# A change to a kernel

A Trainium2 kernel in Tile. Each change is traced through the code before it is run; then its result is given, and at the end why.

## The inputs

From the reference program:

~~~python
kernel_name = 'mk_gnn_preln_d1_gnn_r8_e49cb8'
_drawn_inputs = setup_inputs
def setup_inputs(seed: int=0):
    np.random.seed(seed)
    _w = jnp.asarray
    def _rec_inputs():
        import jax
        import jax.numpy as jnp
        _gk = jax.random.key(seed)
        x = -0.0003713 + 1 * jax.random.normal(jax.random.fold_in(_gk, 1), (6250, 256), jnp.float32)
        src = jax.random.randint(jax.random.fold_in(_gk, 2), (100000,), 0, 6250, jnp.int32)
        dst = jax.random.randint(jax.random.fold_in(_gk, 3), (100000,), 0, 6250, jnp.int32)
        _o = jnp.argsort(dst, stable=True)
        src = src[_o]
        dst = dst[_o]
        return (x, src, dst)
    x, src, dst = _rec_inputs()
    def _L0_gnn_setup():
        import jax, jax.numpy as jnp
        import numpy as np
        N = 6250
        E = 100000
        C = 256
        NOUT = 64
        NL = 4
        def _glorot(key, shape):
            fan_in, fan_out = (shape[-2], shape[-1])
            lim = np.sqrt(6.0 / (fan_in + fan_out)).astype(np.float32)
            return jax.random.uniform(key, shape, jnp.float32, -lim, lim)
        key = jax.random.key(seed)
        ks = jax.random.split(key, 16)
        inp = {'x': jax.random.normal(ks[0], (N, C), jnp.float32), 'src': jax.random.randint(ks[1], (E,), 0, N, jnp.int32), 'dst': jax.random.randint(ks[2], (E,), 0, N, jnp.int32), 'W1s': _glorot(ks[3], (NL - 1, C, C)), 'b1s': jax.random.normal(ks[4], (NL - 1, C), jnp.float32) * 0.01, 'W2s': _glorot(ks[5], (NL - 1, C, C)), 'b2s': jax.random.normal(ks[6], (NL - 1, C), jnp.float32) * 0.01, 'W3s': _glorot(ks[7], (NL - 1, C, C)), 'b3s': jax.random.normal(ks[8], (NL - 1, C), jnp.float32) * 0.01, 'cW1': _glorot(ks[9], (C, C)), 'cb1': jax.random.normal(ks[10], (C,), jnp.float32) * 0.01, 'cW2': _glorot(ks[11], (C, NOUT)), 'cb2': jax.random.normal(ks[12], (NOUT,), jnp.float32) * 0.01, 'cW3': _glorot(ks[13], (NOUT, C)), 'cb3': jax.random.normal(ks[14], (C,), jnp.float32) * 0.01}
        return inp
    _L0_gnn_all = _L0_gnn_setup()
    _L0_gnn_in = {k: v for k, v in _L0_gnn_all.items() if k in ('W1s', 'b1s', 'W2s', 'b2s', 'W3s', 'b3s', 'cW1', 'cb1', 'cW2', 'cb2', 'cW3', 'cb3')}
    del _L0_gnn_all
    return {'x': x, 'src': src, 'dst': dst, 'L0_gnn_W1s': _L0_gnn_in['W1s'], 'L0_gnn_b1s': _L0_gnn_in['b1s'], 'L0_gnn_W2s': _L0_gnn_in['W2s'], 'L0_gnn_b2s': _L0_gnn_in['b2s'], 'L0_gnn_W3s': _L0_gnn_in['W3s'], 'L0_gnn_b3s': _L0_gnn_in['b3s'], 'L0_gnn_cW1': _L0_gnn_in['cW1'], 'L0_gnn_cb1': _L0_gnn_in['cb1'], 'L0_gnn_cW2': _L0_gnn_in['cW2'], 'L0_gnn_cb2': _L0_gnn_in['cb2'], 'L0_gnn_cW3': _L0_gnn_in['cW3'], 'L0_gnn_cb3': _L0_gnn_in['cb3']}
def setup_inputs(seed=0):
    import zlib
    import numpy as np
    out = dict(_drawn_inputs(seed))
    spreads = {}
    factors = {'x': 36.531,
     'L0_gnn_b1s': 64.0,
     'L0_gnn_b2s': 39.015,
     'L0_gnn_b3s': 29.823,
     'L0_gnn_cb1': 200.0,
     'L0_gnn_cb2': 200.0,
     'L0_gnn_cb3': 200.0}
    for name, (base, spread) in spreads.items():
        noise = np.random.default_rng([zlib.crc32(name.encode()), seed]).standard_normal(out[name].shape)
        drawn = base * np.exp(spread * noise) if base else spread * noise
        out[name] = jnp.asarray(drawn.astype(out[name].dtype))
    for name, factor in factors.items():
        out[name] = (out[name] * factor).astype(out[name].dtype)
    return out
~~~

## The kernel

This version passes the check below. Parts that the changes do not touch are left out, as marked.

~~~python
from contextlib import ExitStack
import concourse.bass as bass
import concourse.tile as tile
from concourse import mybir
from concourse.masks import make_identity
from concourse._compat import with_exitstack
F32 = mybir.dt.float32
I32 = mybir.dt.int32
U8 = mybir.dt.uint8
F32R = mybir.dt.float32r
BF16 = mybir.dt.bfloat16
AF = mybir.ActivationFunctionType
OP = mybir.AluOpType
PSUM = bass.MemoryType.PSUM
DRAM = bass.MemoryType.DRAM
P = 128
# ... lines 17 to 36 left out
):
    nc = tc.nc
    N, C = x.shape
    (E,) = src.shape
    NLAYER = W1s.shape[0]
    NOUT = cW2.shape[1]
    EPS = 1e-5
    KC = C // P
    NT = -(-N // P)
    LAST = N - (NT - 1) * P
    EC = -(-E // P)
    NB = NT + 1
# ... lines 49 to 52 left out
    GN = 4
    groups = [(t, min(GN, NT - t)) for t in range(0, NT, GN)]
    const = ctx.enter_context(tc.tile_pool(name="const", bufs=1))
    dram = ctx.enter_context(tc.tile_pool(name="dram", bufs=1, space=DRAM))
    ident = const.tile([P, P], F32, name="ident")
    make_identity(nc, ident)
    iota_lo = const.tile([P, P], F32, name="iota_lo")
    nc.gpsimd.iota(iota_lo, pattern=[[1, P]], base=0, channel_multiplier=0,
                   allow_small_or_imprecise_dtypes=True)
# ... lines 62 to 69 left out
    slots = dram.tile([P * NSLOT, 1], I32, name="slots")
# ... lines 71 to 107 left out
    with tc.tile_pool(name="prep", bufs=1) as prep, tc.tile_pool(
        name="norm", bufs=2
    ) as norm, tc.tile_pool(
        name="prep_ps", bufs=2, space=PSUM
    ) as pps, tc.tile_pool(name="prep_ps1", bufs=1, space=PSUM) as pps1:
# ... lines 113 to 133 left out
        hi = prep.tile([P, EC], F32, name="hi")
# ... lines 135 to 145 left out
        nc.gpsimd.iota(before_i, pattern=[[1, P]], base=0, channel_multiplier=-1)
        before = prep.tile([P, P], F32, name="before")
        nc.vector.tensor_scalar(before, before_i, 0.0, None, op0=OP.is_gt)
        iota_t = prep.tile([P, NSLOT], F32, name="iota_t")
        nc.gpsimd.iota(iota_t, pattern=[[1, NSLOT]], base=0, channel_multiplier=0,
                       allow_small_or_imprecise_dtypes=True)
# ... lines 152 to 161 left out
        tiles = prep.tile([P, NB], F32, name="tiles")
# ... lines 163 to 165 left out
        base = prep.tile([P, NB], F32, name="base")
# ... lines 167 to 169 left out
        nc.tensor.matmul(prior, before, cnt, start=True, stop=True)
# ... lines 171 to 180 left out
        first = prep.tile([P, 1], F32, name="first")
# ... lines 182 to 192 left out
        for b in range(NB):
            run = pps.tile([P, EC], F32, name="run")
# ... lines 195 to 197 left out
        slot = prep.tile([P, EC], I32, name="slot")
        nc.vector.tensor_copy(slot, rank)
        lane = prep.tile([P, EC], I32, name="lane")
        nc.vector.tensor_scalar(lane, slot, P - 1, None, op0=OP.bitwise_and)
        nc.vector.tensor_scalar(slot, slot, 7, None, op0=OP.arith_shift_right)
        addr = prep.tile([P, EC], I32, name="addr")
        nc.vector.scalar_tensor_tensor(addr, lane, float(NSLOT), slot, op0=OP.mult, op1=OP.add)
        scatters = []
        for c in range(EC):
            st = nc.gpsimd.indirect_dma_start(
                out=slots[:, :],
                out_offset=bass.IndirectOffsetOnAxis(ap=addr[:, c:c + 1], axis=0),
                in_=packed[:, c:c + 1],
                in_offset=None,
            )
            tc.declare_no_dep(st.ins, group="scatter", reason="each edge has a slot of its own")
# ... lines 214 to 216 left out
        held = prep.tile([P, NSLOT], I32, name="held")
# ... lines 218 to 224 left out
        nc.vector.tensor_scalar(idx, held, 7, None, op0=OP.arith_shift_right)
        held_lo = prep.tile([P, NSLOT], I32, name="held_lo")
        nc.vector.tensor_scalar(held_lo, held, P - 1, None, op0=OP.bitwise_and)
# ... lines 228 to 234 left out
    def load_b(name, ap):
# ... lines 236 to 238 left out
        with nc.allow_non_contiguous_dma(reason="a bias, by partition"):
            nc.scalar.dma_start(out=t, in_=ap.rearrange("(k p) -> p k", p=p))
        return t
    def load_bcast(name, ap):
        t = wpool.tile([P, C], F32, name=name)
        nc.scalar.dma_start(out=t, in_=bass.AP(tensor=ap.tensor, offset=ap.offset,
# ... lines 245 to 247 left out
    for l in range(NLAYER):
# ... lines 249 to 259 left out
    hots = ctx.enter_context(tc.tile_pool(name="hots", bufs=AHEAD + 4))
    ps_e = ctx.enter_context(tc.tile_pool(name="ps_e", bufs=3, space=PSUM))
    ps_m = ctx.enter_context(tc.tile_pool(name="ps_m", bufs=5, space=PSUM))
    def aggregate(table):
        rows, hot, at = {}, {}, {}
        def ready(j):
            rows[j] = gath.tile([P, C], F32, name="rows")
            nc.gpsimd.indirect_dma_start(
                out=rows[j], out_offset=None, in_=table[:, :],
                in_offset=bass.IndirectOffsetOnAxis(ap=idx[:, j:j + 1], axis=0),
# ... lines 270 to 272 left out
        with tc.manual_schedule(engines={mybir.EngineType.DVE}):
            for j in range(AHEAD):
                ready(j)
            for j in range(NTILE):
                if j % GR == 0:
                    _, at = nc.values_load_multi_w_load_instructions(
# ... lines 279 to 285 left out
                dest = acc[:, bass.ds(at[j % GR], C)]
                nc.vector.tensor_tensor(dest, dest, sums, OP.add)
    def dense(hin, k, w, b, m, width, name):
# ... lines 289 to 291 left out
        for i in range(mc):
            ps = ps_m.tile([P, GN * P], F32, name="ps")
            for c in range(k):
                nc.tensor.matmul(ps[:mp, :width], w[:, c, i * P:i * P + mp], hin[:, c, :width],
                                 start=(c == 0), stop=(c == k - 1))
            nc.scalar.activation(ht[:mp, i, :width], ps[:mp, :width], AF.Relu, bias=b[:mp, i:i + 1])
        return ht
    def mlp(weights, mid, table):
        w1, b1, w2, b2, w3, b3 = weights
        for t0, n in groups:
            width = n * P
            ht = work.tile([P, KC, GN * P], F32, name="ht")
            for c in range(KC):
                ps = ps_m.tile([P, GN * P], F32, name="ps")
                for i in range(n):
                    nc.tensor.transpose(ps[:, i * P:(i + 1) * P],
                                        acc3[:, t0 + i, c * P:(c + 1) * P], ident)
                nc.vector.tensor_copy(ht[:, c, :width], ps[:, :width])
            h1 = dense(ht, KC, w1, b1, C, width, "h1")
            h2 = dense(h1, KC, w2, b2, mid, width, "h2")
            if table is None:
                xt = load_x(work, t0, n)
                nc.gpsimd.tensor_tensor(xt[:, :n, :], xt[:, :n, :],
                                        b3[:, None, :].to_broadcast([P, n, C]), OP.add)
                o = work.tile([P, GN, C], F32, name="o")
            for i in range(0, n, 2):
                m = min(2, n - i)
                ps = ps_m.tile([P, 2, C], F32, name="ps")
                for q in range(m):
                    cols = slice((i + q) * P, (i + q + 1) * P)
                    if table is None:
                        nc.tensor.matmul(ps[:, q, :], h2[:mid, 0, cols], w3, start=True, stop=True)
                    else:
                        for c in range(KC):
                            nc.tensor.matmul(ps[:, q, :], h2[:, c, cols], w3[:, c, :],
                                             start=(c == 0), stop=(c == KC - 1))
                if table is None:
                    nc.vector.tensor_tensor(o[:, i:i + m, :], ps[:, :m, :], xt[:, i:i + m, :], OP.add)
                else:
                    nc.vector.tensor_tensor(acc3[:, t0 + i:t0 + i + m, :], ps[:, :m, :],
                                            b3[:, None, :].to_broadcast([P, m, C]), OP.add)
# ... lines 333 to 336 left out
    for l in range(NLAYER):
        aggregate(tables[l])
        mlp(layers[l], C, tables[l + 1])
    aggregate(tables[NLAYER])
    mlp(head, NOUT, None)
@with_exitstack
def sorted_edges(
# ... lines 344 to 347 left out
    src: bass.AP,
    dst: bass.AP,
# ... lines 350 to 362 left out
):
    nc = tc.nc
    N, C = x.shape
    (E,) = src.shape
    NLAYER = W1s.shape[0]
    NOUT = cW2.shape[1]
    EPS = 1e-5
    KC = C // P
    NT = -(-N // P)
    LAST = N - (NT - 1) * P
    GD = 4
    NSUB = 2 * NT
    GSUB = 64 // GD
    HW = NT * GD
    W = 512
    AHEAD = 3
    BATCH = 4
    Q = P // 4
    TS = 9
    T = 2 * TS
    CUT = (3, 5)
    ROUNDS = [(3, 3), (4, 4), (0, 5), (1, 6), (2, 7), (None, 8)]
    EB = -(-E // P)
    NEAR = 11 * P
    EC = 892
    FULL = 112
    assert NSUB < P and FULL * EC < E <= FULL * EC + EC + 1
    gone = [(0, 4), (4, 4), (8, 4), (12, 4), (16, 3), (44, 4), (48, 1)]
    panels = [(19, 3), (22, 4), (26, 4), (30, 4), (34, 3), (37, 3), (40, 4), (44, 4)]
    S0 = 2 * panels[0][0]
    assert gone[-2] == panels[-1] and sorted(
        b + i for b, n in gone[:-2] + gone[-1:] + panels for i in range(n)) == list(range(NT))
    NQ = len(gone)
    PW = 4 * T
    left = [T * sum(n for _, n in gone[:q]) for q in range(NQ + 1)]
    const = ctx.enter_context(tc.tile_pool(name="const", bufs=1))
    dram = ctx.enter_context(tc.tile_pool(name="dram", bufs=1, space=DRAM))
    ps_g = ctx.enter_context(tc.tile_pool(name="ps_g", bufs=1, space=PSUM))
    ps_m = ctx.enter_context(tc.tile_pool(name="ps_m", bufs=2, space=PSUM))
    XY = const.tile([P, NT, 2 * C], F32R, name="XY")
    ident = const.tile([P, P], F32, name="ident")
    ident_r = const.tile([P, P], F32R, name="ident_r")
    clT = const.tile([P, 2, GSUB, NSUB - S0], BF16, name="clT")
    cT, loT = clT[:, 0], clT[:, 1]
    idx = const.tile([P, left[NQ]], I32, name="idx")
    rel = const.tile([P, left[NQ]], F32, name="rel")
    colf = const.tile([P, P], F32, name="colf")
# ... lines 410 to 412 left out
    tables = [dram.tile([N, C], F32, name=f"table{l}") for l in range(NLAYER + 1)]
    w31d = [dram.tile([P, (KC + 1) * C], F32, name=f"w31_{l}") for l in range(NLAYER)]
    mats = [dram.tile([P, n, NT * P], U8, name=f"mat{p}") for p, (_, n) in enumerate(panels)]
    def rows_io(ap, t0, n, sb, load):
        whole = n if t0 + n < NT or LAST == P else n - 1
        if whole:
            d = ap[t0 * P:(t0 + whole) * P, :].rearrange("(t p) c -> p t c", p=P)
            s = sb[:, :whole, :]
            nc.sync.dma_start(out=s if load else d, in_=d if load else s)
        if whole < n:
            for r0, r1 in ((0, LAST // 16 * 16), (LAST // 16 * 16, LAST)):
                d = ap[(t0 + whole) * P + r0:(t0 + whole) * P + r1, :]
                s = sb[r0:r1, whole, :]
                nc.sync.dma_start(out=s if load else d, in_=d if load else s)
# ... lines 427 to 431 left out
    def load_biases(pool):
        R = 3 * NLAYER + 2
# ... lines 434 to 441 left out
        bias = const.tile([P, KC, R], F32, name="bias")
        def turn():
            ps = ps_m.tile([P, W], F32, name="ps")
            for k in range(KC):
                nc.tensor.transpose(ps[:, k * R:(k + 1) * R], rows[:, k * P:(k + 1) * P],
                                    ident[:R, :R])
            nc.scalar.copy(bias, ps[:, :KC * R].rearrange("p (k r) -> p k r", k=KC))
        n = NLAYER + 1
        return turn, ([bias[:, :, l] for l in range(n)],
                      [bias[:, :, n + l] for l in range(NLAYER)] + [bias[:, :, R - 1]],
                      [bias[:, :, n + NLAYER + l] for l in range(NLAYER)])
    def fused(pool, w3_aps, w1_aps):
        loaded = []
        def load(l):
            if l < NLAYER:
                loaded.append((load_w("w3", w3_aps[l], pool, nc.scalar, bufs=2),
                               load_w("w1n", w1_aps[l], pool, nc.scalar, bufs=2)))
        load(0)
        load(1)
        yield
        for l in range(NLAYER):
            w3, w1 = loaded[l]
            w3t = pool.tile([P, KC, C], F32, name="w3t", bufs=1)
            for k in range(KC):
                ps = ps_m.tile([P, W], F32, name="ps")
                for i in range(KC):
                    nc.tensor.transpose(ps[:, i * P:(i + 1) * P], w3[:, i, k * P:(k + 1) * P],
                                        ident)
                nc.scalar.copy(w3t[:, k, :], ps[:, :C])
            b3b = pool.tile([P, KC, P], F32, name="b3b", bufs=1)
            nc.gpsimd.tensor_copy(b3b, b3[l][:, :, None].to_broadcast([P, KC, P]))
            yield
            w = pool.tile([P, KC + 1, C], F32, name="w31", bufs=1)
            for i in range(KC + 1):
                ps = ps_m.tile([P, W], F32, name="ps")
                for k in range(KC):
                    left = w3t[:, k, i * P:(i + 1) * P] if i < KC else b3b[:, k, :]
                    nc.tensor.matmul(ps[:, :C], left, w1[:, k, :], start=(k == 0),
                                     stop=(k == KC - 1))
                nc.scalar.copy(w[:, i, :], ps[:, :C])
# ... lines 482 to 500 stand in the diff
        ones = pool.tile([P, P], F32, name="ones", bufs=1)
        nc.vector.memset(ones, 1.0)
        edge = pool.tile([P, GSUB + 1], F32, name="edge", bufs=1)
        nc.gpsimd.iota(edge, pattern=[[-GD, GSUB + 1]], base=0, channel_multiplier=0,
                       allow_small_or_imprecise_dtypes=True)
        nc.gpsimd.tensor_scalar(edge, edge, 0.5, None, op0=OP.add)
        firsts = pool.tile([1, EB], F32, name="near", bufs=1)
        nc.vector.tensor_copy(firsts, firsts_i)
        half = pool.tile([P, 2], F32, name="half", bufs=1)
        junk = pool.tile([P, NEAR], BF16, name="junk", bufs=1)
        for h in range(2):
            e0, e1 = h * (EB // 2), EB // 2 if h == 0 else EB
            ps = ps_m.tile([P, W], F32, name="ps")
            nc.tensor.matmul(ps[:NSUB, :e1 - e0], ones[0:1, :NSUB], firsts[:, e0:e1],
                             start=True, stop=True)
            nc.vector.tensor_scalar(junk[:NSUB, e0:e1], ps[:NSUB, :e1 - e0], low[:NSUB, 0:1], None,
                                    op0=OP.is_lt, op1=OP.add, accum_out=half[:NSUB, h:h + 1])
        at = pool.tile([P, 1], F32, name="at_f", bufs=1)
        nc.vector.tensor_tensor(at[:NSUB], half[:NSUB, 0:1], half[:NSUB, 1:2], OP.add)
        nc.vector.tensor_scalar(at[:NSUB], at[:NSUB], -1.0, float(P), op0=OP.add, op1=OP.mult)
# ... lines 521 to 531 stand in the diff
            nc.gpsimd.iota(place_i[:, q, :], pattern=[[1, PW]], base=T * b, channel_multiplier=-TS)
# ... lines 533 to 569 stand in the diff
        nc.vector.tensor_copy(both[:NSUB, 0:1], first[:NSUB, 0:1])
        nc.vector.tensor_copy(both[:NSUB, 1:2], low[:NSUB])
        nc.vector.tensor_scalar(some[:NSUB], place_i[:NSUB], float(TS - 1), None, op0=OP.is_le)
        nc.vector.scalar_tensor_tensor(sel[:NSUB], place_i[:NSUB], 0.0, some[:NSUB],
                                       op0=OP.is_ge, op1=OP.mult)
        ps = ps_m.tile([P, W], F32, name="ps")
        for q in range(NQ):
            nc.tensor.matmul(ps[:PW, 2 * q:2 * q + 2], sel[:NSUB, q, :], both[:NSUB, :],
                             start=True, stop=True)
        spread = pool.tile([P, NQ, 2], F32, name="spread", bufs=1)
        nc.vector.tensor_copy(spread[:PW], ps[:PW, :2 * NQ].rearrange("p (q t) -> p q t", t=2))
        part = pool.tile([P, NQ], F32, name="part", bufs=1)
        nc.vector.scalar_tensor_tensor(part[:PW], spread[:PW, :, 1], float(-T), spread[:PW, :, 0],
                                       op0=OP.mult, op1=OP.add)
        for q, (b, _) in enumerate(gone):
            nc.vector.tensor_scalar(part[:PW, q:q + 1], part[:PW, q:q + 1], place[:PW, 0:1],
                                    float(T * P * b), op0=OP.add, op1=OP.add)
        skip = pool.tile([P, NQ], F32, name="skip", bufs=1)
        nc.vector.tensor_scalar(skip[:PW], part[:PW], float(E - P), None, op0=OP.min)
        from_i = pool.tile([P, NQ], I32, name="from_i", bufs=1)
        nc.vector.tensor_copy(from_i[:PW], skip[:PW])
        nc.vector.tensor_tensor(skip[:PW], part[:PW], skip[:PW], OP.subtract)
        base = pool.tile([P, NQ], F32, name="base", bufs=1)
        nc.vector.tensor_scalar(base[:PW], spread[:PW, :, 1], -1.0, None, op0=OP.add)
        gds = pool.tile([P, 2, NQ, P], I32, name="near_i", bufs=1)
        gd, gs = gds[:, 0], gds[:, 1]
        for q, (_, n) in enumerate(gone):
            for w, e in ((gd, dst), (gs, src)):
                nc.gpsimd.indirect_dma_start(
                    out=w[:n * T, q, :], out_offset=None, in_=e.rearrange("(o e) -> o e", o=1),
                    in_offset=bass.IndirectOffsetOnAxis(ap=from_i[:n * T, q:q + 1], axis=1),
                )
# ... lines 602 to 634 stand in the diff
                                    op0=OP.subtract)
            nc.vector.scalar_tensor_tensor(fd[:n * T, q, :], colf[:n * T], skip[:n * T, q:q + 1],
                                           fd[:n * T, q, :], op0=OP.is_ge, op1=OP.mult)
            nc.scalar.copy(fs[:n * T, q, :], gs[:n * T, q, :])
        for t, o in ((fd, rel), (fs, idx)):
            ps = ps_m.tile([P, W], F32, name="ps")
            for q, (_, n) in enumerate(gone):
                nc.tensor.transpose(ps[:, left[q]:left[q + 1]], t[:n * T, q, :],
                                    ident[:n * T, :n * T])
            if o is rel:
                nc.vector.tensor_scalar(o, ps[:, :left[NQ]], -1.0, None, op0=OP.add)
# ... lines 646 to 658 stand in the diff
        nc.vector.tensor_scalar(wrong[:NSUB, 2:3], less[:NSUB, GSUB:], float(NEAR), None,
                                op0=OP.is_ge)
        nc.vector.scalar_tensor_tensor(wrong[:NSUB, 2:3], first[:NSUB, GSUB:], float(E),
                                       wrong[:NSUB, 2:3], op0=OP.is_lt, op1=OP.mult)
        nc.vector.tensor_scalar(size[:NSUB, 0:1], less[:NSUB, GSUB:], less[:NSUB, 0:1],
                                float(TS * P), op0=OP.subtract, op1=OP.is_gt)
        nc.vector.tensor_scalar(size[:NSUB, 1:2], less[:NSUB, Q // GD:Q // GD + 1],
                                less[:NSUB, 0:1], float(CUT[1] * P), op0=OP.subtract, op1=OP.is_gt)
        nc.vector.tensor_scalar(size[:NSUB, 2:3], less[:NSUB, Q // GD:Q // GD + 1],
                                less[:NSUB, 0:1], float(CUT[0] * P), op0=OP.subtract, op1=OP.is_lt)
        nc.vector.tensor_reduce(wrong[:NSUB, 3:4], size[:NSUB, 0:3], axis=mybir.AxisListType.X,
                                op=OP.max)
        bad = ps_m.tile([P, W], F32, name="ps")
        nc.tensor.matmul(bad[:1, :4], ones[:, 0:1], wrong, start=True, stop=True)
        total = pool.tile([1, 1], F32, name="total", bufs=1)
        nc.vector.tensor_reduce(total, bad[:1, :4], axis=mybir.AxisListType.X, op=OP.add)
        nc.vector.tensor_scalar(good, total, 0.0, None, op0=OP.is_equal)
        yield
    def normed(pool, ps_t, ps_z):
        G = 6
        w1 = load_w("w1_0", W1s[0], pool, nc.scalar, bufs=1)
        mv = pool.tile([P, NT, nc.vector.BN_AGGR_DIM], F32, name="mv", bufs=1)
        rstd = pool.tile([P, NT], F32, name="rstd", bufs=1)
        shift = pool.tile([P, NT], F32, name="shift", bufs=1)
        xs, h, ht, zp, zs = {}, {}, {}, {}, {}
        pairs = [(i, min(2, NT - i)) for i in range(0, NT, 2)]
        def load(t0):
            n = min(G, NT - t0)
            xs[t0] = pool.tile([P, G, C], F32, name="xs", bufs=4)
            if t0 + n == NT and LAST < P:
                nc.gpsimd.memset(xs[t0][:, n - 1, :], 0.0)
            rows_io(x, t0, n, xs[t0], True)
        def moments(s):
            i0, n = pairs[s]
            for i in range(i0, i0 + n):
                stats = pool.tile([P, nc.vector.BN_STATS_DIM], F32, name="stats", bufs=4)
                nc.vector.bn_stats(stats, xs[i // G * G][:, i % G, :])
                nc.vector.bn_aggr(mv[:, i, :], stats)
            if (i0 + n) % G == 0 or i0 + n == NT:
                t0 = (i0 + n - 1) // G * G
                std = pool.tile([P, G], F32, name="std", bufs=2)
                m = i0 + n - t0
                nc.scalar.activation(std[:, :m], mv[:, t0:t0 + m, 1], AF.Sqrt, bias=eps)
                nc.vector.reciprocal(rstd[:, t0:t0 + m], std[:, :m])
                nc.vector.scalar_tensor_tensor(shift[:, t0:t0 + m], mv[:, t0:t0 + m, 0], -1.0,
                                               rstd[:, t0:t0 + m], op0=OP.mult, op1=OP.mult)
        def scale(s):
            i0, n = pairs[s]
            h[s] = pool.tile([P, 2, C], F32, name="h", bufs=2)
            for i in range(i0, i0 + n):
                nc.scalar.activation(h[s][:, i - i0, :], xs[i // G * G][:, i % G, :], AF.Relu,
                                     bias=shift[:, i:i + 1], scale=rstd[:, i:i + 1])
        def turn(s):
            n = pairs[s][1]
            hs = h.pop(s)
            pt = ps_t.tile([P, W], F32, name="agg")
            for c in range(KC):
                for i in range(n):
                    nc.tensor.transpose(pt[:, (c * 2 + i) * P:(c * 2 + i + 1) * P],
                                        hs[:, i, c * P:(c + 1) * P], ident)
            ht[s] = pool.tile([P, KC, 2 * P], F32, name="ht", bufs=2)
            nc.scalar.copy(ht[s][:, :, :n * P],
                           pt.rearrange("p (c n) -> p c n", c=KC)[:, :, :n * P])
        def times(s):
            n = pairs[s][1]
            t = ht.pop(s)
            zp[s] = ps_z.tile([P, W], F32, name="bp")
            for i in range(n):
                for c in range(KC):
                    nc.tensor.matmul(zp[s][:, i * C:(i + 1) * C], t[:, c, i * P:(i + 1) * P],
                                     w1[:, c, :], start=(c == 0), stop=(c == KC - 1))
        def high(s):
# ... lines 731 to 737 stand in the diff
            nc.vector.tensor_tensor(XY[:, i0:i0 + n, C:],
                                    zp.pop(s)[:, :n * C].rearrange("p (i c) -> p i c", c=C),
                                    XY[:, i0:i0 + n, :C].bitcast(F32), OP.subtract)
        def keep(s):
            i0, n = pairs[s]
            rows_io(tables[0], i0, n, zs.pop(s), False)
        for t0 in range(0, 4 * G, G):
            load(t0)
        yield
        for s in range(G):
# ... lines 748 to 759 stand in the diff
            name="ps_t", bufs=2, space=PSUM
        ) as ps_t, tc.tile_pool(name="ps_z", bufs=2, space=PSUM) as ps_z:
            looked = look(prep)
            next(looked)
            rows = normed(prep, ps_t, ps_z)
            next(rows)
            make_identity(nc, ident)
            nc.vector.tensor_copy(ident_r, ident)
            nc.vector.memset(eps, EPS)
            turn_biases, (b1, b2, b3) = load_biases(prep)
            ahead_w = fused(prep, [W3s[l] for l in range(NLAYER)],
                            [W1s[l + 1] for l in range(NLAYER - 1)] + [cW1])
            next(ahead_w)
            next(looked)
            for t, n, b in ((cols, HW, 1), (lanes, P, 0), (colf, P, 0)):
                nc.gpsimd.iota(t, pattern=[[1, n]], base=b, channel_multiplier=0,
                               allow_small_or_imprecise_dtypes=True)
# ... lines 777 to 788 stand in the diff
        work = ctx.enter_context(tc.tile_pool(name="work", bufs=1))
        mat = {}
        weights = {}
        def load_weights(l):
            w2 = load_w("w2", W2s[l] if l < NLAYER else cW2, work, nc.sync)
            if l < NLAYER:
                w3 = work.tile([P, KC + 1, C], F32, name="w3")
                nc.sync.dma_start(out=w3.rearrange("p k c -> p (k c)"), in_=w31d[l])
            else:
                w3 = late.tile([NOUT, C], F32, name="cw3", bufs=1)
                nc.sync.dma_start(out=w3, in_=cW3)
                row = late.tile([P, C], F32, name="cb3r", bufs=1)
                nc.sync.dma_start(out=row, in_=bass.AP(tensor=cb3.tensor, offset=cb3.offset,
                                                       ap=[[0, P], [1, C]]))
                w3 = (w3, row)
            weights[l] = w2, w3
        batches = [(p, s, q0) for p, (b0, n) in enumerate(panels)
                   for s in range(2 * b0, 2 * (b0 + n)) for q0 in range(0, GSUB, BATCH)]
        hot = {}
        pairs = {}
        def pair(hots, k):
            if k < len(batches):
                s = batches[k][1]
                pairs[s] = hots.tile([P, 2, GSUB, 2], BF16, name="pairs", bufs=3)
                nc.scalar.copy(pairs[s], clT[:, :, :, s - S0, None].to_broadcast([P, 2, GSUB, 2]))
        def one_hot(o, values, which, n):
            shape = [P, BATCH, n // 2, 2]
            nc.vector.tensor_tensor(
                o.rearrange("p q (n t) -> p q n t", t=2),
                values.rearrange("p (n t) -> p n t", t=2)[:, None, :, :].to_broadcast(shape),
                which[:, :, None, :].to_broadcast(shape), OP.is_equal)
        def low_hot(hots, k):
            if k < len(batches):
                p, s, q0 = batches[k]
                lo = hots.tile([P, BATCH, P], BF16, name="lo", bufs=2)
                one_hot(lo, lanes, pairs[s][:, 1, q0:q0 + BATCH, :], P)
                hot[k] = [lo]
        def high_hot(hots, k):
            if k < len(batches):
                p, s, q0 = batches[k]
                hi = hots.tile([P, BATCH, HW], BF16, name="hi", bufs=2)
                one_hot(hi, cols, pairs[s][:, 0, q0:q0 + BATCH, :], HW)
                hot[k].append(hi)
        def build(hots, ats, ps_b):
            each = GSUB // BATCH
# ... lines 834 to 837 left out
            for k, (p, s, q0) in enumerate(batches):
                i, half = divmod(s - 2 * panels[p][0], 2)
                if half == 0 and q0 == 0:
                    at = ats.tile([P, NT, P], U8, name="at", bufs=2)
                lo, hi = hot.pop(k)
                if q0 == 0:
                    pair(hots, k + each)
                for q in range(0, BATCH, 2):
# ... lines 846 to 849 left out
                    bp = ps_b.tile([P, W], F32, name="bp")
                    for m in range(2):
                        nc.tensor.matmul(bp[:, m * HW:(m + 1) * HW], lo[:, q + m, :],
                                         hi[:, q + m, :], start=True, stop=True)
                    d = half * 64 + (q0 + q) * GD
                    o = at[:, :, d:d + 2 * GD].rearrange("p h (i d) -> p h i d", i=2)
                    v = bp[:, :2 * HW].rearrange("p (i h d) -> p h i d", i=2, d=GD)
                    step += 1
                    if step % 4:
                        nc.scalar.copy(o, v)
                    else:
                        nc.vector.tensor_copy(o, v)
                    if half and q0 + q + 2 == GSUB:
                        own = at[:, panels[p][0] + i, :]
                        nc.vector.tensor_tensor(own, own, ident, OP.add)
                        nc.sync.dma_start(out=mats[p][:, i, :], in_=at.rearrange("p h d -> p (h d)"))
                    yield
        CH = 7
        def fetch(l, p):
            n = panels[p][1]
            c = len(mat.setdefault((l, p), [])) * P
            at = chunks.tile([P, 4, CH * P], U8, name="at", bufs=5)
            nc.sync.dma_start(out=at[:, :n, :], in_=mats[p][:, :, c:c + CH * P])
            mat[l, p].extend(at[:, :n, j * P:(j + 1) * P] for j in range(CH))
# ... lines 874 to 876 left out
        def tick():
            now[0] += 1
            run = [f for t, f in due if t <= now[0]]
            due[:] = [(t, f) for t, f in due if t > now[0]]
            for f in run:
# ... lines 882 to 884 left out
        def split(j, m, z):
            nc.scalar.copy(XY[:, j:j + m, :C], z[:, :m, :])
            later(1, lambda: nc.vector.tensor_tensor(XY[:, j:j + m, C:], z[:, :m, :],
                                                     XY[:, j:j + m, :C].bitcast(F32), OP.subtract))
        def reload(l, j):
            if (l, j) in used and (l, j) in kept and l < NLAYER:
# ... lines 891 to 907 left out
        def mlp(l, b0, n, h1, hurry):
            w = n * P
            end = l == NLAYER
# ... lines 911 to 915 left out
            def second(i):
                if i == 0:
                    h2.append(work.tile([P, KC, W], F32, name="h2"))
                ps = ps_m.tile([P, W], F32, name="ps")
                for c in range(KC):
                    nc.tensor.matmul(ps[:mp, :w], weights[l][0][:, c, i * P:i * P + mp],
                                     h1[:, c, :w], start=(c == 0), stop=(c == KC - 1))
                later(2, lambda: nc.scalar.activation(h2[0][:mp, i, :w], ps[:mp, :w], AF.Relu,
                                                      bias=b2[l][:mp, i:i + 1]))
            def third(i):
                m = min(2, n - i)
                w3 = weights[l][1]
                if end:
# ... lines 929 to 932 left out
                    nc.vector.tensor_tensor(xt[:, :m, :], xt[:, :m, :],
                                            w3[1][:, None, :].to_broadcast([P, m, C]), OP.add)
                ps = ps_m.tile([P, W], F32, name="ps")
                for q in range(m):
                    nodes = slice((i + q) * P, (i + q + 1) * P)
                    o = ps[:, q * C:(q + 1) * C]
# ... lines 939 to 944 left out
                v = ps[:, :m * C].rearrange("p (q c) -> p q c", c=C)
                if end:
                    z = late.tile([P, 2, C], F32, name="z", bufs=2)
                    later(2, lambda: nc.vector.tensor_tensor(z[:, :m, :], v, xt[:, :m, :], OP.add))
# ... lines 949 to 951 left out
                later(2, lambda: nc.vector.tensor_tensor(
                    z[:, :m, :], v, w3[:, KC:, :].to_broadcast([P, m, C]), OP.add))
                def store():
# ... lines 955 to 962 left out
                    if sum(1 for k, _ in kept if k == l) == NT:
# ... lines 964 to 966 left out
            def at(t, fn):
                due.append((t, fn))
            for i in range(-(-mid // P)):
                at(start + i, lambda i=i: second(i))
            for i in range(0, n, 2):
                at(start + 5 - hurry + i // 2, lambda i=i: third(i))
        class Gathered:
            def __init__(self, l):
                self.l, self.sent, self.done = l, 0, 0
                self.first = None
# ... lines 977 to 980 left out
                self.alone = {b + i for b, n, i, _ in self.blocks}
# ... lines 982 to 985 left out
                for _, rounds in self.visits:
# ... lines 987 to 990 left out
            def begin(self, t):
                self.first = when[t] + LEAD
                self.pace = (when[self.end] - self.first) / (self.upto[-1] - self.upto[1])
            def send(self, upto):
                while self.sent < min(upto, self.n):
                    g, rounds = self.visits[self.sent]
                    for k in self.tiles(rounds):
                        for h in range(2):
# ... lines 999 to 1001 left out
                            nc.gpsimd.indirect_dma_start(
                                out=t, out_offset=None, in_=tables[self.l][:, :],
                                in_offset=bass.IndirectOffsetOnAxis(ap=idx[:, o:o + 1], axis=0),
                            )
                    self.sent += 1
            def advance(self):
                if self.first is None:
                    return
                self.send(self.done + ahead[self.l > 0])
                while self.done < self.n and when[min(now[0], len(units))] >= self.first + (
                        self.upto[self.done + 1] - self.upto[1]) * self.pace:
                    self.add()
                    self.send(self.done + ahead[self.l > 0])
            def one_hots(self, v):
# ... lines 1016 to 1018 left out
                for r in rounds:
                    hot = work.tile([P, 2, 2, Q], F32, name="hot", bufs=6)
                    for i, k in enumerate(ROUNDS[r]):
                        if k is not None:
                            self.hots[r, i] = hot[:, i, :, :]
                            nc.vector.tensor_tensor(
                                hot[:, i, :, :],
                                colf[:, None, i * Q:(i + 1) * Q].to_broadcast([P, 2, Q]),
                                rel[:, o + k:o + k + TS + 1:TS, None].to_broadcast([P, 2, Q]),
                                OP.is_equal)
            def add(self):
                v = self.done
                g, rounds = self.visits[v]
                b, n, i, _ = self.blocks[g]
                if rounds[0] == 0:
                    self.sums = ps_g.tile([P, W], F32, name="sums")
# ... lines 1035 to 1038 left out
                    used.add((self.l, b + i, 0))
                    if (self.l, b + i, 1) in used:
                        used.add((self.l, b + i))
# ... lines 1042 to 1058 left out
            def finish(self, b, n, g, sums):
                u = work.tile([P, C], F32, name="u", bufs=1)
                later(1, lambda: nc.scalar.copy(u, sums[:, :C]))
                if g == 0:
                    self.h1 = work.tile([P, KC, W], F32, name="h1", bufs=2)
                h1 = self.h1
                def turn():
# ... lines 1066 to 1071 left out
                    if i == 1 or g == n - 1:
                        for c in range(KC):
                            nc.scalar.activation(h1[:, c, (g - i) * P:(g + 1) * P],
                                                 self.pt[:, c, :(i + 1) * P], AF.Relu,
                                                 bias=b1[self.l][:, c:c + 1])
# ... lines 1077 to 1088 left out
        for l, p, _ in units:
# ... lines 1090 to 1113 left out
        def product(l, p, ps_a, beside):
# ... lines 1115 to 1141 left out
            for c in range(KC):
# ... lines 1143 to 1145 left out
                else:
                    nc.scalar.activation(h1[:, c, :w], agg[c][:, :w], AF.Relu,
                                         bias=b1[l][:, c:c + 1])
# ... lines 1149 to 1159 left out
        chunks = ctx.enter_context(tc.tile_pool(name="chunks", bufs=1))
        with tc.tile_pool(name="hots", bufs=1) as hots, tc.tile_pool(
            name="ats", bufs=1
        ) as ats, tc.tile_pool(name="rings", bufs=AHEAD + 2) as rings, tc.tile_pool(
            name="gath", bufs=24
        ) as gath, tc.tile_pool(
            name="ps_a", bufs=2, space=PSUM
        ) as ps_a, tc.tile_pool(name="ps_b", bufs=2, space=PSUM) as ps_b:
# ... lines 1168 to 1241 left out
~~~

## The check

Each version is built for the chip and then run in the instruction-level simulator with its race detector on. The run must end, and the outputs must be finite and agree with the reference within bounds. A version can fail by a data race, a semaphore race, a deadlock, NaN or inf, wrong values, a read of memory that it has not written, or a refusal by the build. The simulator fills memory that was never written with NaN and refuses most reads of bytes that still belong to an earlier tile. Tile gives a tile its slot at its first write; tiles of one tag take their slots in the order in which the code first writes them, while other ready work may be reordered; a deadlock over slots is found when the kernel is built.

## Change 1, to the kernel above

~~~diff
--- before.py
+++ after.py
@@ -482,19 +482,26 @@
             nc.sync.dma_start(out=w31d[l], in_=w.rearrange("p k c -> p (k c)"))
             load(l + 2)
             yield
+    split_e = dram.tile([E + P, 2], F32, name="split_e")
     def look(pool):
-        firsts_i = pool.tile([1, EB], I32, name="near_i", bufs=1)
+        firsts_i = pool.tile([1, EB], I32, name="hi", bufs=1)
         with nc.allow_non_contiguous_dma(reason="each tile's first destination"):
             nc.sync.dma_start(out=firsts_i, in_=bass.AP(tensor=dst.tensor, offset=dst.offset,
                                                         ap=[[0, 1], [P, EB]]))
         FAR = 1 << 20
-        run = pool.tile([P, EC + 1], I32, name="run", bufs=1)
-        nc.gpsimd.memset(run, FAR)
+        REST = E - FULL * EC
+        early = pool.tile([P, GSUB * P * 2], F32, name="wds", bufs=1)
+        run = early[:, :EC + 1].bitcast(I32)
+        srcs = early[:, P * 8:P * 8 + EC].bitcast(I32)
+        two = early[:, P * 16:P * 16 + 2 * EC].rearrange("p (e t) -> p e t", t=2)
+        nc.gpsimd.memset(run[96:, :], FAR)
+        nc.gpsimd.memset(srcs[96:, :], 0)
+        for w, e, n in ((run, dst, EC + 1), (srcs, src, EC)):
+            nc.sync.dma_start(out=w[:FULL, :], in_=bass.AP(tensor=e.tensor, offset=e.offset,
+                                                           ap=[[EC, FULL], [1, n]]))
+            nc.sync.dma_start(out=w[FULL:FULL + 1, :REST],
+                              in_=e[FULL * EC:E].rearrange("(o e) -> o e", o=1))
         yield
-        nc.sync.dma_start(out=run[:FULL, :], in_=bass.AP(tensor=dst.tensor, offset=dst.offset,
-                                                         ap=[[EC, FULL], [1, EC + 1]]))
-        nc.sync.dma_start(out=run[FULL:FULL + 1, :E - FULL * EC],
-                          in_=dst[FULL * EC:E].rearrange("(o e) -> o e", o=1))
         low = pool.tile([P, 1], F32, name="low", bufs=1)
         nc.gpsimd.iota(low, pattern=[[0, 1]], base=0, channel_multiplier=64,
                        allow_small_or_imprecise_dtypes=True)
@@ -521,11 +528,31 @@
         nc.vector.tensor_scalar(at[:NSUB], at[:NSUB], 0.0, float(E - NEAR), op0=OP.max, op1=OP.min)
         at_i = pool.tile([P, 1], I32, name="at_i", bufs=1)
         nc.vector.tensor_copy(at_i[:NSUB], at[:NSUB])
+        U = FULL + 1
+        hi4 = pool.tile([P, EC], I32, name="near", bufs=1)
+        low4 = pool.tile([P, EC], I32, name="junk2", bufs=1)
+        lane = pool.tile([P, EC], I32, name="junk", bufs=1)
+        nc.vector.tensor_scalar(lane[:U], srcs[:U], P - 1, None, op0=OP.bitwise_and)
+        nc.vector.tensor_scalar(hi4[:U], srcs[:U], 5, ~3, op0=OP.arith_shift_right,
+                                op1=OP.bitwise_and)
+        nc.vector.tensor_scalar(low4[:U], run[:U, :EC], GD - 1, None, op0=OP.bitwise_and)
+        nc.vector.scalar_tensor_tensor(two[:U, :, 0], low4[:U], 1.0, hi4[:U],
+                                       op0=OP.add, op1=OP.add)
+        nc.scalar.copy(two[:U, :, 1], lane[:U])
+        wrong = pool.tile([P, 4], F32, name="wrong", bufs=1)
+        nc.vector.memset(wrong, 0.0)
+        down = pool.tile([P, EC], F32, name="junk2", bufs=1)
+        nc.vector.tensor_tensor(down, run[:, 1:EC + 1], run[:, :EC], OP.is_lt)
+        nc.vector.tensor_reduce(wrong[:, 0:1], down, axis=mybir.AxisListType.X, op=OP.max)
         near_i = pool.tile([P, NEAR], I32, name="near_i", bufs=1)
         nc.gpsimd.indirect_dma_start(
             out=near_i[:NSUB, :], out_offset=None, in_=dst.rearrange("(o e) -> o e", o=1),
             in_offset=bass.IndirectOffsetOnAxis(ap=at_i[:NSUB, 0:1], axis=1),
         )
+        nc.scalar.dma_start(out=split_e[:FULL * EC, :].rearrange("(p e) t -> p (e t)", p=FULL),
+                            in_=two[:FULL].rearrange("p e t -> p (e t)"))
+        nc.scalar.dma_start(out=split_e[FULL * EC:, :].rearrange("(p e) t -> p (e t)", p=1),
+                            in_=two[FULL:U, :REST + P, :].rearrange("p e t -> p (e t)"))
         yield
         place_i = pool.tile([P, NQ, PW], I32, name="hi", bufs=1)
         for q, (b, _) in enumerate(gone):
@@ -533,37 +560,41 @@
         place = pool.tile([P, 1], F32, name="place", bufs=1)
         nc.gpsimd.iota(place, pattern=[[0, 1]], base=0, channel_multiplier=P,
                        allow_small_or_imprecise_dtypes=True)
-        node = pool.tile([P, GSUB], F32, name="node", bufs=1)
-        nc.gpsimd.iota(node, pattern=[[GD, GSUB]], base=0, channel_multiplier=64,
-                       allow_small_or_imprecise_dtypes=True)
         yield
         near = pool.tile([P, NEAR], F32, name="near", bufs=1)
         nc.vector.tensor_scalar(near[:NSUB], near_i[:NSUB], low[:NSUB, 0:1], None, op0=OP.subtract)
         less = pool.tile([P, GSUB + 1], F32, name="less", bufs=1)
         junk2 = pool.tile([P, NEAR], BF16, name="junk2", bufs=1)
+        starts = pool.tile([NSUB, GSUB], I32, name="starts", bufs=1)
+        wds = pool.tile([P, GSUB, P, 2], F32, name="wds", bufs=1)
+        def windows(q0, q1):
+            nc.vector.tensor_scalar(starts[:, q0:q1], less[:NSUB, q0:q1], at[:NSUB, 0:1], 2.0,
+                                    op0=OP.add, op1=OP.mult)
+            for q in range(q0, q1):
+                nc.gpsimd.indirect_dma_start(
+                    out=wds[:NSUB, q, :, :].rearrange("p e t -> p (e t)"), out_offset=None,
+                    in_=split_e.rearrange("(o e) t -> o (e t)", o=1),
+                    in_offset=bass.IndirectOffsetOnAxis(ap=starts[:, q:q + 1], axis=1),
+                )
         DV = 11
-        for q in range(GSUB + 1):
-            if q < DV:
+        for q0, q1, a0, a1 in ((0, 4, 11, 13), (4, 8, 13, 15), (8, 11, 15, 17)):
+            for q in range(a0, a1):
+                nc.scalar.activation(junk2[:NSUB], near[:NSUB], AF.Sign, bias=edge[:NSUB, q:q + 1],
+                                     accum_out=less[:NSUB, q:q + 1])
+            for q in range(q0, q1):
                 nc.vector.tensor_scalar(junk[:NSUB], near[:NSUB], float(GD * q), None,
                                         op0=OP.is_lt, op1=OP.add, accum_out=less[:NSUB, q:q + 1])
-            else:
-                nc.scalar.activation(junk2[:NSUB], near[:NSUB], AF.Sign, bias=edge[:NSUB, q:q + 1],
-                                     accum_out=less[:NSUB, q:q + 1])
+            if q1 < DV:
+                windows(q0, q1)
                 yield
         nc.vector.tensor_scalar(less[:NSUB, DV:], less[:NSUB, DV:], -0.5, float(NEAR // 2),
                                 op0=OP.mult, op1=OP.add)
+        windows(8, GSUB)
         first = pool.tile([P, GSUB + 1], F32, name="first", bufs=1)
         nc.vector.tensor_scalar(first[:NSUB], less[:NSUB], at[:NSUB, 0:1], None, op0=OP.add)
-        starts = pool.tile([NSUB, GSUB], I32, name="starts", bufs=1)
-        nc.vector.tensor_scalar(starts, first[:NSUB, :GSUB], float(E - P), None, op0=OP.min)
-        wd = pool.tile([P, GSUB, P], I32, name="wd", bufs=1)
-        ws = pool.tile([P, GSUB, P], I32, name="ws", bufs=1)
-        for q in range(GSUB):
-            for w, e in ((wd, dst), (ws, src)):
-                nc.gpsimd.indirect_dma_start(
-                    out=w[:NSUB, q, :], out_offset=None, in_=e.rearrange("(o e) -> o e", o=1),
-                    in_offset=bass.IndirectOffsetOnAxis(ap=starts[:, q:q + 1], axis=1),
-                )
+        size = pool.tile([P, GSUB], F32, name="size", bufs=1)
+        nc.vector.tensor_tensor(size[:NSUB], less[:NSUB, 1:], less[:NSUB, :GSUB], OP.subtract)
+        yield
         both = pool.tile([P, 2], F32, name="both", bufs=1)
         sel = pool.tile([P, NQ, PW], F32, name="near_i", bufs=1)
         some = pool.tile([P, NQ, PW], F32, name="rel", bufs=1)
@@ -602,33 +633,20 @@
         yield
         H = GSUB // 4
         for q0 in range(0, GSUB, H):
-            cut = slice(q0, q0 + H)
             r = pool.tile([P, H, P], F32, name="rel", bufs=1)
-            f = pool.tile([P, H, P], F32, name="f", bufs=1)
-            hi = pool.tile([P, H, P], I32, name="hi", bufs=1)
-            nc.vector.tensor_tensor(r[:NSUB], wd[:NSUB, cut, :],
-                                    node[:NSUB, cut, None].to_broadcast([NSUB, H, P]), OP.subtract)
-            nc.vector.tensor_scalar(hi[:NSUB], ws[:NSUB, cut, :], 5, ~3, op0=OP.arith_shift_right,
-                                    op1=OP.bitwise_and)
-            nc.vector.scalar_tensor_tensor(f[:NSUB], r[:NSUB], 1.0, hi[:NSUB],
-                                           op0=OP.add, op1=OP.add)
-            nc.vector.scalar_tensor_tensor(f[:NSUB], r[:NSUB], 0.0, f[:NSUB],
-                                           op0=OP.is_ge, op1=OP.mult)
-            nc.vector.scalar_tensor_tensor(r[:NSUB], r[:NSUB], float(GD - 1), f[:NSUB],
-                                           op0=OP.is_le, op1=OP.mult)
-            hi = pool.tile([P, H, P], I32, name="hi", bufs=1)
-            nc.vector.tensor_scalar(hi[:NSUB], ws[:NSUB, cut, :], P - 1, None, op0=OP.bitwise_and)
-            nc.scalar.copy(f[:NSUB], hi[:NSUB])
-            for t, o in ((r, cT), (f, loT)):
-                for i in range(0, H, 4):
-                    ps = ps_m.tile([P, W], F32, name="ps")
-                    for k in range(4):
-                        nc.tensor.transpose(ps[:, k * NSUB:(k + 1) * NSUB], t[:NSUB, i + k, :],
-                                            ident[:NSUB, :NSUB])
-                    nc.scalar.copy(o[:, q0 + i:q0 + i + 4, :],
-                                   ps[:, :4 * NSUB].rearrange("p (q s) -> p q s", q=4)[:, :, S0:])
+            for k in range(H):
+                nc.vector.scalar_tensor_tensor(
+                    r[:NSUB, k, :], colf[:NSUB], size[:NSUB, q0 + k:q0 + k + 1],
+                    wds[:NSUB, q0 + k, :, 0], op0=OP.is_lt, op1=OP.mult)
+            for t, o in ((r, cT), (wds[:, q0:q0 + H, :, 1], loT)):
+                ps = ps_m.tile([P, W], F32, name="ps")
+                for k in range(H):
+                    nc.tensor.transpose(ps[:, k * NSUB:(k + 1) * NSUB], t[:NSUB, k, :],
+                                        ident[:NSUB, :NSUB])
+                nc.scalar.copy(o[:, q0:q0 + H, :],
+                               ps[:, :H * NSUB].rearrange("p (q s) -> p q s", q=H)[:, :, S0:])
             yield
-        fd = pool.tile([P, NQ, P], F32, name="wd", bufs=1)
+        fd = pool.tile([P, NQ, P], F32, name="wds", bufs=1)
         fs = pool.tile([P, NQ, P], F32, name="near", bufs=1)
         for q, (_, n) in enumerate(gone):
             nc.vector.tensor_scalar(fd[:n * T, q, :], gd[:n * T, q, :], base[:n * T, q:q + 1], None,
@@ -646,13 +664,6 @@
             else:
                 nc.vector.tensor_copy(o, ps[:, :left[NQ]])
         yield
-        wrong = pool.tile([P, 4], F32, name="wrong", bufs=1)
-        nc.vector.memset(wrong, 0.0)
-        down = pool.tile([P, EC], F32, name="near", bufs=1)
-        nc.vector.tensor_tensor(down, run[:, 1:EC + 1], run[:, :EC], OP.is_lt)
-        nc.vector.tensor_reduce(wrong[:, 0:1], down, axis=mybir.AxisListType.X, op=OP.max)
-        size = pool.tile([P, GSUB], F32, name="size", bufs=1)
-        nc.vector.tensor_tensor(size[:NSUB], less[:NSUB, 1:], less[:NSUB, :GSUB], OP.subtract)
         nc.vector.tensor_scalar(size[:NSUB], size[:NSUB], float(P), None, op0=OP.is_gt)
         nc.vector.tensor_reduce(wrong[:NSUB, 1:2], size[:NSUB], axis=mybir.AxisListType.X,
                                 op=OP.max)
@@ -731,7 +742,7 @@
             i0, n = pairs[s]
             v = zp[s][:, :n * C].rearrange("p (i c) -> p i c", c=C)
             nc.scalar.copy(XY[:, i0:i0 + n, :C], v)
-            zs[s] = pool.tile([P, 2, C], F32, name="zs", bufs=2)
+            zs[s] = pool.tile([P, 2, C], F32, name="zs", bufs=3)
             nc.scalar.copy(zs[s][:, :n, :], v)
         def low(s):
             i0, n = pairs[s]
@@ -748,12 +759,12 @@
             moments(s)
         yield
         for s in range(len(pairs) + 5):
-            if s % (G // 2) == 0 and s and s * 2 + 3 * G < NT:
-                load(s * 2 + 3 * G)
             for lag, f in ((3, high), (0, scale), (1, turn), (2, times), (-G, moments), (3, low),
                            (5, keep)):
                 if 0 <= s - lag < len(pairs) and (f is not moments or s - lag >= G):
                     f(s - lag)
+            if s % (G // 2) == G // 2 - 1 and (s + 1) * 2 + 3 * G < NT:
+                load((s + 1) * 2 + 3 * G)
             yield
     with tc.manual_schedule():
         with tc.tile_pool(name="prep", bufs=2) as prep, tc.tile_pool(
@@ -777,12 +788,10 @@
             next(looked)
             next(rows)
             turn_biases()
-            for _ in range(2 * NLAYER):
-                next(looked)
-                next(ahead_w)
-            next(looked)
+            for _ in ahead_w:
+                pass
             for i, _ in enumerate(rows):
-                if i >= 4 and i % 4 == 0:
+                if i < 3 or i % 2 == 0:
                     next(looked, None)
             for _ in looked:
                 pass
~~~

### Trace

1. The hunks in order.
 - `split_e` is added in DRAM. `firsts_i` moves to tag "hi". `run`, `srcs` and `two` become views of `early`, tag "wds", with four loads before the first yield.
 - `hi4` (tag "near"), `low4` and `down` (tag "junk2"), `lane` (tag "junk") and `wrong` are placed ahead of the `near_i` gather. Two scalar-queue DMAs store to `split_e`.
 - `node` goes. `starts` and `wds` arrive early, `windows` issues 16 gathers, and the counting loop is regrouped. `size` moves up.
 - The H loop masks with `colf` and `size` and transposes `wds` directly. `fd` moves to tag "wds".
 - The later `wrong`/`down`/`size` block is removed.
 - `zs` gets bufs=3, `load` moves to the end of the trip, and the driver drains `ahead_w` first.

2. Extent of `early`: 16*128*2 = 4096 floats, 16384 bytes per partition. `run` holds floats 0..892, `srcs` 1024..1915 and `two` 2048..3831. They are disjoint and inside the tile.

3. Are all bytes of `run` and `srcs` written before they are read? FULL*EC = 112*892 = 99904, so REST = 96. The memsets cover partitions 96..127, then the DMAs cover 0..111 and row 112 columns 0..95. Partition 111 of `run` reads through element 99904, inside E. `down` reads 128 partitions, all covered, and in row 112 the tail is FAR, so no false descent appears. `two` is computed for U = 113 partitions over all 892 columns. These reads are covered.

4. Does the `split_e` store match in size? The first covers 99904 rows. The second covers E+P-99904 = 224 rows, and REST+P = 224. The largest window begins at first = E, doubled to 200000, plus 256 values = 200256 = 2*(E+P). It fits exactly.

5. Arithmetic of the packed value: (dst & 3) + 1 + ((src >> 5) & ~3) equals relative destination plus one plus 4*(src >> 7). The old r was dst minus the group's first node, and the sub-block bases are multiples of 4, so the low two bits agree. The mask `colf < size` keeps the first size entries of a window, which are the edges of that group. A window past the end meets the FAR tail, where size cuts it. Values agree.

6. Tags with bufs=1 now have new tenants, so each needs the earlier tile to be finished when the new one is first written. Tag "hi": `firsts_i` is last read by `nc.vector.tensor_copy(firsts, firsts_i)`, before `place_i` is written. Tag "near": `firsts` is last read by the two matmuls, `hi4` comes next and is last read by the `two[:U, :, 0]` instruction, then `near` follows. Tag "junk2": `low4` ends at that same instruction, `down` ends at its reduce, and then `junk2` follows. Tag "wds": `early` ends at the stores and at `down`, and `wds` is first written in `windows`. These chains run forward only.

7. Tag "junk". The first tile is `junk = pool.tile([P, NEAR], BF16, name="junk", bufs=1)`, first written in the `for h in range(2)` loop. The second is `lane = pool.tile([P, EC], I32, name="junk", bufs=1)`, first written by `nc.vector.tensor_scalar(lane[:U], srcs[:U], P - 1, ...)`. Is the first tile finished by then? The counting loop still writes `nc.vector.tensor_scalar(junk[:NSUB], near[:NSUB], float(GD * q), ...)` for q in 0..10. Those 11 writes go to the tile made before `lane`.

8. Consequence by hand. One slot exists for "junk". The old tile takes it at h = 0. A tile is released only when every accessor of it is done, the last being the write at q = 10. `lane` needs the slot at its first write, so its first write depends on that q = 10 write.
 - The q = 0 write stands later on the Vector engine than the `lane` write, under `tc.manual_schedule()`, so it cannot move in front.
 - Through the same Vector order a second path closes the cycle as well: q = 0 reads `near`, which takes the "near" slot only after `hi4` is released. `hi4` is read by the `two` instruction, placed behind `lane` in the Vector order.
 The `lane` write waits for q = 10, and q = 10 stands behind `lane`. That is a cycle over slots.

9. Could the two be separate slots because of dtype or size? Tiles of one name share here by design: `near_i` and `sel` share with different shapes, and `fd` joins "wds" deliberately. The pool sizes a tag to its largest tile, so 3568 bytes against 2816 changes only the size. `prep` has bufs=2 by default, but both calls state bufs=1. No second slot exists.

10. Another moved tile is `wrong`: it is written first by the memset and the reduce, then read at the end under the same name, with one tile. `size` is read by the masks before its in-place `is_gt`; the order holds.

11. Row loads: at s = 2, `load(24)` takes the slot of `xs[0]`, whose `scale` reads for pairs 0..2 were issued at s = 0..2. Rows 24 are needed by `moments` for pair 12 at s = 6. The order is forward. `zs` with three slots only relaxes waits.

12. Weighing: sizes, coverage and values of the new path hold, while the stale `junk` handle used after `lane` claims its only slot gives a cycle on every schedule. It is expected to be met when the slots are assigned at build, before any data moves. The forecast is a deadlock.

Verdict before the run: it deadlocks (chance of passing: 4 in 100).

### Result

The version deadlocked.

~~~text
DeadlockException: Deadlock detected!
Tile ps_259 (needed by I-260, InstMatmult from kernel.py::468) is waiting for a slot of tag 'ps' (without tag= or offset=, a tile's tag is its name) of pool 'ps_m' (bufs=2); all of that tag's slots are held by ps_250, ps_255.
Tile junk_176 (needed by I-177, InstTensorScalarPtr from kernel.py::535) is waiting for a slot of tag 'junk' (without tag= or offset=, a tile's tag is its name) of pool 'prep' (bufs=1); all of that tag's slots are held by junk_161.
If the tiles on a line above must be live at the same time, raise bufs= for their tag or give some of them another tag.
  line 1247, in kernel: with tile.TileContext(nc) as tc:
~~~

## Trying a fix

Steps 7 and 8 found it: junk_176, first written at line 535, is `lane`, and its holder junk_161 is the old `junk`. Missing is a fresh `junk` after `lane`. The `ps_259` line follows: `ps_250` and `ps_255` await Scalar copies queued behind the copy of `lane`.

~~~diff
--- before.py
+++ after.py
@@ -565,4 +565,5 @@
         nc.vector.tensor_scalar(near[:NSUB], near_i[:NSUB], low[:NSUB, 0:1], None, op0=OP.subtract)
         less = pool.tile([P, GSUB + 1], F32, name="less", bufs=1)
+        junk = pool.tile([P, NEAR], BF16, name="junk", bufs=1)
         junk2 = pool.tile([P, NEAR], BF16, name="junk2", bufs=1)
         starts = pool.tile([NSUB, GSUB], I32, name="starts", bufs=1)
~~~

The old `junk` now ends in the `h` loop, `lane` ends at the copy into `two[:U, :, 1]`, and the fresh tile is first written at q = 0, so the slot passes forward only. No tag or byte is added. The tags "hi", "near", "junk2" and "wds" hand over in program order too. What remains is a second fault that the build never reached, in the windows of `split_e` or in a left-out line. Chance of passing: 88 in 100.

The patched version passed the check.

The run confirms that the slot cycle was the fault and that nothing it hid fails the check: the windows of `split_e` and the other shared tags pass in the simulator, though the patched version was not run on a chip. The patch cures the fault. It gives up no part of the change and leaves the slot count alone. The printed lines show no other stale handle to mend.

## Why change 1 failed

A tile keeps its slot until its last access, and a later tile of a tag whose slots are all held waits at its first write. The check's rules on slots and the message's "all of that tag's slots are held" give the wait at the first write. Before the change, `junk` was the only tile of its tag in the printed lines, so its late writes through the same name blocked nobody.

On a chip. The build stops while the instructions are being ordered, so no program exists and nothing reaches a chip.

The trace in hindsight. Steps 7 and 8 decided the case, and they hold: the handle is not rebound, and the tag has one slot.

Step 9 holds too: 892 * 4 = 3568 bytes against 1408 * 2 = 2816, with one slot stated in both calls. Step 4 recounts to 200256.

The trace did not foresee the second line of the message, the stalled `ps` tag. The pass of the patched version, which differs from the failing one only by the new `junk` tile, bears out for the simulator what steps 3 to 6, 10 and 11 closed by reading.

To carry over. When a change puts a new tile on an existing tag, find the earlier tile whose slot it must take (with bufs=1, the one just before it) and search for every later use of that tile's Python name, including loops in later sections. Each write or read through the old handle keeps the slot held. If such an access is queued behind the new tile's first write on the same engine in a fixed order, or depends on that write through data or another slot, it closes a cycle. An access that can still run before that write only delays it.
